# A change to a kernel

A Trainium2 kernel in raw Bass. Each change is traced through the code before it is run; then its result is given, and at the end why.

## The inputs

The reference program's inputs, by name, type and shape:

~~~text
x: float32 [64, 128, 128]
adj: float32 [128, 128]
L0_gnn_Wg0: float32 [128, 128]
L0_gnn_bg0: float32 [128]
L0_gnn_Wg1: float32 [128, 128]
L0_gnn_bg1: float32 [128]
L0_gnn_Wih: float32 [4, 512, 128]
L0_gnn_Whh: float32 [4, 512, 128]
L0_gnn_bih: float32 [4, 512]
L0_gnn_bhh: float32 [4, 512]
L1_gnn_W: float32 [128, 128]
L1_gnn_a: float32 [256, 1]
L2_gnn_Wqkv: float32 [128, 384]
L2_gnn_Wo: float32 [128, 128]
L3_gnn_W1: float32 [128, 128]
L3_gnn_b1: float32 [128]
L3_gnn_W2: float32 [128, 128]
L3_gnn_b2: float32 [128]
~~~

## The kernel

This version passes the check below. Parts that the changes do not touch are left out, as marked.

~~~python
from contextlib import ExitStack
import numpy as np
import concourse.bass as bass
from concourse import mybir
F32 = mybir.dt.float32
BF16 = mybir.dt.bfloat16
U32 = mybir.dt.uint32
ALU = mybir.AluOpType
ACT = mybir.ActivationFunctionType
AX = mybir.AxisListType
P = 128
B = 64
D = 128
GB = 4
NG = B // GB
W4 = GB * D
SKIPS = 4
ALPHA = 0.2
NEG = -1e30
EPS = 1e-5
BATCH = {1: 4, 2: 8, 3: 8, 4: 16}
STEPS = P - 2
POINTS = (32, 64, 64)
KB = 16
NB = P // 2 // KB
PACE = (5, 4, 4)
TWIST_PACE = 6
def ds(a, n):
    return slice(a, a + n)
def v4(t, s, f):
    return t[:, 0:s * 2 * f].rearrange("p (s c f) -> p s c f", s=s, c=2)
class Chain:
    def __init__(self, eng, sem, base=0):
        self.eng, self.sem, self.n = eng, sem, base
    def note(self, ins):
        self.n += 1
        ins.then_inc(self.sem, 1)
        return self.n
    def __call__(self, ins):
        self.eng.wait_ge(self.sem, self.note(ins))
STATS_AT = 0
PRE_AT = 6
FINISH_AT = 8
GRAPH_AT = 10
LSTM_AT = GRAPH_AT + 2 * NG + 1
def gates(s):
    return (0, 2, 1, 3) if s else (0, 2, 3)
class Unit:
    def __init__(self, p, it, s, h):
        self.p, self.it, self.s, self.h = p, it, s, h
        self.gb, self.nw = BATCH[p], P // p
        self.n = self.gb * self.nw
        self.b0 = (2 * it + h) * self.gb
# ... lines 54 to 80 left out
UNITS = timetable()
GATES_AT, PRODUCT_AT, FINISH_UNIT_AT = {}, {}, {}
# ... lines 83 to 87 left out
FIRST_MIXER_STEPS = max(STEPS, UNITS[-1].finish_at + 1)
N_GATES = UNITS[-1].k0 + len(gates(UNITS[-1].s))
HALVES = 2 * (NG + 1)
GAT_H, ATT_H = 0, HALVES + 2
N_HALVES = ATT_H + HALVES + 1
SLOTS = [("gat", k) for k in range(-1, NG + 1)] + [("root", 3)] + [("att", k) for k in range(-1, NG + 1)] + [("root", 4)]
def needs(slot):
    kind, k = slot
    if kind == "root":
        return (ATT_H if k == 3 else N_HALVES + 1) - 1
    h0 = GAT_H if kind == "gat" else ATT_H
    return h0 + (2 * k + 2 if k < NG else 2 * NG - 1)
def block_ends():
    ends, h = [], 0
    for ps in range(len(POINTS)):
        for b in range(NB):
            h += sum(1 for s in range(b * KB, (b + 1) * KB) if s % PACE[ps] == PACE[ps] - 1)
            ends.append(h)
        h += 2
    return ends
def slot_of_block(n):
    reach = block_ends()[n] + (0 if n % NB == NB - 1 else 2)
    return max(j for j in range(len(SLOTS)) if needs(SLOTS[j]) <= reach)
HIST_AFTER = max(j for j in range(len(SLOTS)) if needs(SLOTS[j]) <= block_ends()[NB - 1] + 2)
BLOCKS_AFTER = {}
for _n in range(len(POINTS) * NB):
    BLOCKS_AFTER.setdefault(slot_of_block(_n), []).append(_n)
def build(nc, A_, out_d):
    with ExitStack() as ctx:
        sb = lambda n, s, d=F32: ctx.enter_context(nc.sbuf_tensor(n, s, d))
        sem = lambda n: ctx.enter_context(nc.semaphore(n))
        sems = lambda names: [sem(n) for n in names.split()]
        bank = [ctx.enter_context(nc.psum_tensor(f"bank{i}", [P, 512], F32)) for i in range(8)]
        ident, low, upper, sub, ones, iota_f, limit_row = [sb(n, [P, P]) for n in "ident low upper sub ones iota_f limit_row".split()]
        identb = sb("identb", [P, P], BF16)
        half, grid, limit = sb("half", [P, 1]), sb("grid", [P, POINTS[0]]), sb("limit", [P, 1])
        adj, A, A1, Ln = [sb(n, [P, P]) for n in "adj A A1 Ln".split()]
        X3 = [sb(f"X3{i}", [P, 3]) for i in range(2)]
        sa, g2 = sb("sa", [P, 3]), sb("g2", [P, 2])
        V, GAM = sb("V", [P, P]), sb("GAM", [P, P])
        col = {n: sb("col_" + n, [P, 1]) for n in (
            "deg rowsum diag pos inv dinv root p nb den rec wn sg2 c u sgm mxe mxd mnd lo w cnt1 lam mn idx ss inr lmax sign gcol").split()}
        Nm, NT, XT, VT, D_, QT, TT_ = [sb(n, [P, P]) for n in "Nm NT XT VT D_ QT TT_".split()]
        W01, de, ne2p, eneg = sb("W01", [P, 2 * P]), sb("de", [P, 2 * P]), sb("ne2p", [P, P + 1]), sb("eneg", [P, P + 1])
        d2, n2 = sb("d2", [P, P // 2, 2]), sb("n2", [P, P // 2, 2])
# ... lines 133 to 138 left out
        en8, pc, qc, esg = sb("en8", [P, 8]), sb("pc", [P, 7]), sb("qc", [P, 7]), sb("esg", [P, 7])
        X, HT = sb("X", [P, B, D]), sb("HT", [P, B, P])
        adjT, wg0, wg1, w1T, w1, wo, l3w1, l3w2 = [sb(n, [P, P]) for n in "adjT wg0 wg1 w1T w1 wo l3w1 l3w2".split()]
        brow, rs4, bg4 = sb("brow", [1, 3, P]), sb("rs4", [1, GB, P]), sb("bg4", [1, GB, P])
        wih, whh = sb("wih", [P, SKIPS, 4, P]), sb("whh", [P, SKIPS, 4, P])
        bl, bias = sb("bl", [P, 2, SKIPS * 4]), sb("bias", [P, SKIPS * 4])
        avec, wa = sb("avec", [P, 2]), sb("wa", [P, 2])
# ... lines 146 to 150 left out
        T = [[sb(f"T{i}{k}", [P, W4]) for k in range(6)] for i in range(2)]
        sm = [sb(f"sm{i}", [P, 16]) for i in range(2)]
        G = [sb(f"G{i}", [P, 4, 512]) for i in range(2)]
        C = [sb(f"C{i}", [P, 512]) for i in range(2)]
        H = [sb(f"H{i}", [P, 512]) for i in range(2)]
        HTf = HT[:, :, :].rearrange("p b t -> p (b t)")
        DL = [g[:, :, :].rearrange("p a b -> p (a b)") for g in G]
        PB = [HTf[:, ds(2304 * i, 2304)] for i in range(2)]
        prod = HTf[:, ds(4608, 2048)]
        c_adj, x_in, w_in = sems("c_adj x_in w_in")
        out_done = [sem("out_done0"), sem("out_done1")]
        s_pool, s_const, identb_ready = sems("s_pool s_const identb_ready")
        deg_ps, dinv_in, dinv_rt, dinv_rep, ln_r, ln_t = sems("deg_ps dinv_in dinv_rt dinv_rep ln_r ln_t")
        x_ready, oh_ready, s_ready, gx_ready, sa_ready, root_ready, v_ready, vr_ready, p_ready, kk_ready, gam_ready, w_ready, wr_ready = sems(
            "x_ready oh_ready s_ready gx_ready sa_ready root_ready v_ready vr_ready p_ready kk_ready gam_ready w_ready wr_ready")
        td_in, td_rep, wy_ps, wy_sb, wy_v = sems("td_in td_rep wy_ps wy_sb wy_v")
        m_ready, dl_ready, p_done, pr_ready, sgn_ready, sum_ps, hist_in, hist_ps = sems(
            "m_ready dl_ready p_done pr_ready sgn_ready sum_ps hist_in hist_ps")
        lam_rdy, lam_ps, nrm_in, nrm_rt, z_rdy, z_ps, y_rdy, u_ps, u_sb = sems("lam_rdy lam_ps nrm_in nrm_rt z_rdy z_ps y_rdy u_ps u_sb")
        ch_e, ch_r, ch_n = sems("ch_e ch_r ch_n")
        stats_in, rstd_rt, ln_rdy, pre_pe, pre_sb = sems("stats_in rstd_rt ln_rdy pre_pe pre_sb")
        a_h, a_s0, a_u1, a_s1, a_h1, a_s2, a_u2, a_s3, a_out = [sem("a_" + n) for n in "h s0 u1 s1 h1 s2 u2 s3 out".split()]
        l_pe, l_act, l_ig, l_c, l_t, l_h = [sem("l_" + n) for n in "pe act ig c t h".split()]
        st_T, st_x = sem("st_T"), sem("st_x")
        g_h, g_T, g_hT, g_w, g_wh, g_m, g_e, g_PT, g_pT, g_o, g_x = [sem("g_" + n) for n in "h T hT w wh m e PT pT o x".split()]
        q_h, q_T, q_hT, q_g, q_gT, q_s, q_v, q_vs, q_m, q_e, q_PT, q_pT, q_o, q_x = [sem("q_" + n) for n in "h T hT g gT s v vs m e PT pT o x".split()]
        r_h, r_s0, r_a, r_s1, r_hid, r_s2, r_o2, r_s3, r_out = [sem("r_" + n) for n in "h s0 a s1 hid s2 o2 s3 out".split()]
        blk = ctx.enter_context(nc.Block())
        def half4(t):
            return t[:, :].rearrange("p (b d) -> p b d", b=GB)
        def gate_bank(k):
            return bank[2 + k % 6]
        @blk.sync
        def _(e):
            e.dma_start(adj[:, :], A_["adj"]).then_inc(c_adj, 16)
            for k in range(4):
                e.dma_start(X[:, ds(16 * k, 16), :], A_["x"][ds(16 * k, 16)].rearrange("b t d -> t b d")).then_inc(x_in, 16)
            for g in range(NG):
                e.wait_ge(r_out, g + 1)
                e.dma_start(out_d[ds(g * GB, GB)].rearrange("b t d -> t b d"), half4(T[g % 2][5])).then_inc(out_done[g % 2], 16)
            for s in out_done:
                e.wait_ge(s, 16 * NG // 2)
        @blk.gpsimd
        def _(e):
            e.memset(ones[:, :], 1.0).then_inc(s_pool, 1)
            e.memset(half[:, :], 0.5).then_inc(s_pool, 1)
            e.memset(V[:, STEPS:P], 0.0).then_inc(s_pool, 1)
            e.memset(GAM[:, STEPS:P], 0.0).then_inc(s_pool, 1)
            e.iota(iota_f[:, :], pattern=[[1, P]], base=0, channel_multiplier=0, allow_small_or_imprecise_dtypes=True).then_inc(s_pool, 1)
            e.iota(limit[:, :], pattern=[[0, 1]], base=-P, channel_multiplier=2, allow_small_or_imprecise_dtypes=True).then_inc(s_pool, 1)
            e.iota(limit_row[:, :], pattern=[[2, P]], base=-P, channel_multiplier=0, allow_small_or_imprecise_dtypes=True).then_inc(s_pool, 1)
            e.iota(grid[:, :], pattern=[[1, POINTS[0]]], base=0, channel_multiplier=POINTS[0], allow_small_or_imprecise_dtypes=True).then_inc(s_pool, 1)
            e.wait_ge(s_pool, 8)
            for t, op, base, cm, st in ((ident, ALU.is_equal, 0, 1, -1), (low, ALU.is_gt, 0, 1, -1), (upper, ALU.is_gt, 0, -1, 1), (sub, ALU.is_equal, -1, 1, -1)):
                e.affine_select(out=t[:, :], in_=ones[:, :], compare_op=op, fill=0.0, base=base, pattern=[[st, P]], channel_multiplier=cm).then_inc(s_const, 1)
            e.wait_ge(s_const, 4)
            e.tensor_copy(out=identb[:, :], in_=ident[:, :]).then_inc(identb_ready, 1)
            e.tensor_copy(out=X3[0][:, 1:2], in_=ident[:, 1:2]).then_inc(oh_ready, 1)
            e.wait_ge(dinv_in, 1)
            e.tensor_tensor(out=col["root"][:, :], in0=col["inv"][:, :], in1=half[:, :], op=ALU.pow).then_inc(dinv_rt, 1)
            e.wait_ge(dinv_rep, 1)
            for i in range(FIRST_MIXER_STEPS):
                if i < STEPS:
                    e.wait_ge(sa_ready, i + 1)
                    e.tensor_tensor(out=col["root"][:, :], in0=sa[:, 0:1], in1=half[:, :], op=ALU.pow).then_inc(root_ready, 1)
                if i < STEPS - 1:
                    e.wait_ge(gx_ready, i)
                    e.wait_ge(p_ready, i)
                    e.tensor_copy(out=X3[(i + 1) % 2][:, 1:2], in_=ident[:, ds(i + 2, 1)]).then_inc(oh_ready, 1)
                for x in PRODUCT_AT.get(i, []):
                    u, h, n = x.index, x.h, x.n
                    e.wait_ge(l_act, x.k0 + 2)
                    if u >= 2:
                        e.wait_ge(l_h, u - 1)
                    o = T[h][2] if x.s else C[h]
                    e.tensor_tensor(out=o[:, 0:n], in0=G[h][:, 0, 0:n], in1=G[h][:, 2, 0:n], op=ALU.mult).then_inc(l_ig, 1)
            for ps, f in enumerate(POINTS):
                def table(b):
                    n = ps * NB + b
                    if b == 0:
                        e.wait_ge(m_ready, ps + 1)
                    if n >= 2:
                        e.wait_ge(p_done, n - 1)
                    e.tensor_tensor(out=v4(DL[n % 2], KB, f), in0=M[:, 0:f].unsqueeze(1).unsqueeze(1).to_broadcast([P, KB, 2, f]),
                                    in1=d2[:, ds(b * KB, KB), :].unsqueeze(3).to_broadcast([P, KB, 2, f]), op=ALU.subtract).then_inc(dl_ready, 1)
                table(0)
                for b in range(NB):
                    if b < NB - 1:
                        table(b + 1)
                    n = ps * NB + b
                    e.wait_ge(p_done, n + 1)
                    if n:
                        e.wait_ge(sgn_ready, n)
                    pb = v4(PB[n % 2], KB + 2, f)
                    pr = v4(prod, KB, f)
                    if b < NB - 1:
                        e.tensor_tensor(out=pr, in0=pb[:, 1:KB + 1], in1=pb[:, 2:KB + 2], op=ALU.mult).then_inc(pr_ready, 1)
                    else:
                        e.tensor_tensor(out=pr[:, 0:KB - 1], in0=pb[:, 1:KB], in1=pb[:, 2:KB + 1], op=ALU.mult).then_inc(pr_ready, 1)
                        e.tensor_tensor(out=pr[:, KB - 1, 0], in0=pb[:, KB, 0], in1=pb[:, KB + 1, 0], op=ALU.mult).then_inc(pr_ready, 1)
            e.wait_ge(nrm_in, 1)
            e.tensor_tensor(out=col["root"][:, :], in0=col["inr"][:, :], in1=half[:, :], op=ALU.pow).then_inc(nrm_rt, 1)
        @blk.scalar
        def _(e):
# ... lines 255 to 266 left out
            def ln(g, done):
                for b in range(g * GB, (g + 1) * GB):
                    i = e.activation(T[g % 2][0][:, ds(b % GB * D, D)], X[:, b, :], ACT.Relu, bias=nbias[:, b:b + 1], scale=rstd[:, b:b + 1])
                i.then_inc(done, 1)
            def copy(dst, src, done):
                e.copy(out=dst[:, :], in_=src[:, :]).then_inc(done, 1)
            def root(n):
                e.wait_ge(stats_in, n)
                e.activation(rootv[:, :], var[:, :], ACT.Sqrt).then_inc(rstd_rt, 1)
            for i in range(FIRST_MIXER_STEPS):
# ... lines 277 to 281 left out
                if 0 <= g < NG and not odd:
                    e.wait_ge(a_s0, g + 1)
                    copy(T[g % 2][1], bank[2], a_u1)
                elif 0 <= g < NG:
                    if g + 1 < NG:
                        ln(g + 1, a_h)
                    e.wait_ge(a_s2, g + 1)
                    copy(T[g % 2][3], bank[4], a_u2)
                if i in FINISH_UNIT_AT:
# ... lines 291 to 337 left out
            for it in range(NG // 2):
# ... lines 339 to 344 left out
                for g in pair:
                    e.wait_ge(r_s1, g + 1)
                    e.activation(T[g % 2][2][:, :], bank[4 * (g % 2) + 1][:, :], ACT.Relu, bias=l3b1[:, 0:1]).then_inc(r_hid, 1)
        @blk.tensor
        def _(e):
            bc = lambda v: v.to_broadcast([P, P])
            mm = lambda out, l, r, start=True, stop=True: e.matmul(out, l, r, start=start, stop=stop)
            def each(dst, lhs, rhs, start=True):
                for b in range(GB):
                    i = mm(dst[:, ds(b * P, P)], lhs(b), rhs(b), start=start, stop=start or b == GB - 1)
                return i
            def turn(dst, src):
                for b in range(GB):
                    i = e.transpose(dst[:, ds(b * P, P)], src[:, ds(b * P, P)], ident[:, :])
                return i
            part = lambda t: (lambda b: t[:, ds(b * P, P)])
            whole = lambda t: (lambda b: t[:, :])
            e.wait_ge(c_adj, 16)
            e.wait_ge(s_const, 4)
            mm(bank[0][:, 0:1], adj[:, :], ones[:, 0:1]).then_inc(deg_ps, 1)
            e.wait_ge(dinv_rep, 1)
            mm(bank[1][:, 0:P], bc(col["dinv"][:, 0:1]), ident[:, :]).then_inc(dinv_rep, 1)
            e.wait_ge(ln_r, 1)
            e.transpose(bank[0][:, 0:P], Ln[:, :], ident[:, :]).then_inc(ln_t, 1)
            def one_off():
                e.wait_ge(w_in, 16 * 18)
                mm(bank[2][0:1, 0:P], ones[:, 0:1], adjT[:, :]).then_inc(pre_pe, 1)
                mm(bank[3][:, 0:2], w1T[:, :], avec[:, :]).then_inc(pre_pe, 1)
                mm(bank[4][:, 0:P], qkvT[:, 0, :], qkvT[:, 1, :]).then_inc(pre_pe, 1)
                mm(bank[5][:, 0:P], qkvT[:, 2, :], wo[:, :]).then_inc(pre_pe, 1)
                mm(bank[6][:, 0:P], ones[0:1, :], b2r[0:1, :]).then_inc(pre_pe, 1)
            def window(w):
                i, place = divmod(w, 3)
                g, odd = divmod(i - GRAPH_AT, 2)
                if i == PRE_AT and place == 0:
                    one_off()
                if 0 <= g < NG and not odd and place == 0:
                    if g == 0:
                        e.wait_ge(pre_sb, 7)
                    e.wait_ge(a_h, g + 1)
                    each(bank[2], part(T[g % 2][0]), whole(adjT)).then_inc(a_s0, 1)
                if 0 <= g - 1 < NG and not odd and place == 1:
                    g = g - 1
                    e.wait_ge(a_u2, g + 1)
                    e.wait_ge(a_out, g)
                    mm(bank[5][:, :], brow[0:1, 1, :], rs4[0:1, :, :], stop=False)
                    mm(bank[5][:, :], wg1[:, :], T[g % 2][3][:, :], start=False).then_inc(a_s3, 1)
                    g = g + 1
                if 0 <= g < NG and not odd and place == 2:
                    e.wait_ge(a_u1, g + 1)
                    mm(bank[3][:, :], brow[0:1, 2, :], bg4[0:1, :, :], stop=False)
                    each(bank[3], part(T[g % 2][1]), whole(wg0), start=False).then_inc(a_s1, 1)
                if 0 <= g < NG and odd and place == 1:
                    e.wait_ge(a_h1, g + 1)
                    each(bank[4], part(T[g % 2][2]), whole(adjT)).then_inc(a_s2, 1)
                for x, q in GATES_AT.get(w, []):
                    gate, k, n, h = gates(x.s)[q], x.k0 + q, x.n, x.h
                    if k == 0:
                        e.wait_ge(a_out, NG)
                    if q == 0 and x.needs is not None:
                        e.wait_ge(l_h, x.needs + 1)
                    if q == 0 and x.s:
                        e.wait_ge(l_h, x.index - 1)
                    if k >= 6:
                        e.wait_ge(l_act, k - 5)
                    o = gate_bank(k)[:, 0:n]
                    xs = HT[:, ds(x.b0, x.gb), x.s:x.s + (x.nw - 1) * x.p + 1:x.p]
                    i = mm(o.rearrange("p (b w) -> p b w", b=x.gb), wih[:, x.p - 1, gate, :], xs, stop=(x.s == 0))
                    if x.s:
                        i = mm(o, whh[:, x.p - 1, gate, :], H[h][:, 0:n], start=False)
                    i.then_inc(l_pe, 1)
            for i in range(FIRST_MIXER_STEPS):
                if i < STEPS:
                    xi = X3[i % 2]
                    e.wait_ge(x_ready, 2 * i + 2)
                    e.wait_ge(oh_ready, i + 1)
                    mm(bank[0][:, 0:3], bc(xi[:, 0:1]), xi[:, 0:3]).then_inc(s_ready, 1)
                    mm(bank[1][:, 0:2], A[:, :], xi[:, 0:2]).then_inc(gx_ready, 1)
                window(3 * i)
                if i < STEPS:
                    v = V[:, i:i + 1]
                    e.wait_ge(v_ready, i + 1)
                    mm(bank[0][:, ds(P, P)], bc(v), ident[:, :]).then_inc(vr_ready, 1)
                    e.wait_ge(p_ready, i + 1)
                    mm(bank[0][:, 4:5], bc(v), col["p"][:, :]).then_inc(kk_ready, 1)
                window(3 * i + 1)
                if i < STEPS:
                    e.wait_ge(w_ready, i + 1)
                    mm(bank[1][:, ds(P, P)], bc(col["wn"][:, 0:1]), ident[:, :]).then_inc(wr_ready, 1)
                window(3 * i + 2)
            e.wait_ge(l_h, len(UNITS))
            e.wait_ge(td_in, 2)
            mm(bank[3][:, 0:2 * P], ones[:, :], W01[:, :]).then_inc(td_rep, 1)
            mm(bank[0][:, 0:P], V[:, :], V[:, :]).then_inc(wy_ps, 1)
            e.transpose(bank[1][:, 0:P], V[:, :], ident[:, :]).then_inc(wy_ps, 1)
            def residual_turns(k):
                for g in range(3 * k, min(3 * k + 3, NG)):
                    if g >= 4:
                        e.wait_ge(st_x, g - 3)
                    for b in range(GB):
                        t = e.transpose(bank[4 + g % 4][:, ds(b * P, P)], HT[:, g * GB + b, :], ident[:, :])
                    t.then_inc(st_T, 1)
# ... lines 447 to 530 left out
        def _(e):
            c = lambda n: col[n][:, :]
            TT = lambda o, a, b, op: e.tensor_tensor(out=o, in0=a, in1=b, op=op)
            STT = lambda o, a, s, b, o0, o1: e.scalar_tensor_tensor(out=o, in0=a, scalar=s, in1=b, op0=o0, op1=o1)
            TS = lambda o, a, s1, s2, o0, o1=None: e.tensor_scalar(o, a, s1, s2, o0, *([o1] if o1 else []))
            link = Chain(e, ch_e)
            net = Chain(e, ch_n)
            def rows(b):
                return e.bn_stats(out=stat[:, b, :], in_=X[:, b, :])
            def stats_1():
                net(TT(mean[:, :], stat[:, :, 1], stat[:, :, 4], ALU.add))
                net(TT(dm[:, :], stat[:, :, 1], stat[:, :, 4], ALU.subtract))
                net(TT(var[:, :], stat[:, :, 2], stat[:, :, 5], ALU.add))
                net(TS(var[:, :], var[:, :], 1.0 / D, EPS, ALU.mult, ALU.add))
                net(TT(dm[:, :], dm[:, :], dm[:, :], ALU.mult))
                net(STT(var[:, :], dm[:, :], 0.25, var[:, :], ALU.mult, ALU.add))
                e.reciprocal(out=var[:, :], in_=var[:, :]).then_inc(stats_in, 1)
            def stats_2(n):
                e.wait_ge(rstd_rt, n)
                net(e.reciprocal(out=dm[:, :], in_=rootv[:, :]))
                net(TT(dm[:, :], dm[:, :], var[:, :], ALU.mult))
                net(TT(dm[:, :], dm[:, :], rootv[:, :], ALU.add))
                net(TS(rstd[:, :], dm[:, :], 0.5, None, ALU.mult))
                STT(nbias[:, :], mean[:, :], -0.5, rstd[:, :], ALU.mult, ALU.mult).then_inc(ln_rdy, 1)
            def one_off():
                net(TS(gmask[:, :], adj[:, :], 0.0, NEG, ALU.is_equal, ALU.mult))
                net(TS(cmask[:, :], upper[:, :], NEG, None, ALU.mult))
                net(TT(sq[:, :], ones[:, :], upper[:, :], ALU.subtract))
                net(TT(sq[:, :], sq[:, :], adj[:, :], ALU.mult))
                net(TT(cmask[:, :], cmask[:, :], sq[:, :], ALU.add))
                e.wait_ge(w_in, 16 * 18)
                net(TT(bias[:, :], bl[:, 0, :], bl[:, 1, :], ALU.add))
                e.wait_ge(pre_pe, 5)
                e.tensor_copy(out=brow[0:1, 2, :], in_=bank[2][0:1, 0:P]).then_inc(pre_sb, 1)
                e.tensor_copy(out=wa[:, :], in_=bank[3][:, 0:2]).then_inc(pre_sb, 1)
                e.tensor_copy(out=mqk[:, :], in_=bank[4][:, 0:P]).then_inc(pre_sb, 1)
                e.tensor_copy(out=wvo[:, :], in_=bank[5][:, 0:P]).then_inc(pre_sb, 1)
                e.tensor_copy(out=b2rep[:, :], in_=bank[6][:, 0:P]).then_inc(pre_sb, 1)
                e.wait_ge(pre_sb, 5)
                e.tensor_copy(out=rs4[:, :, :], in_=brow[0:1, 2:3, :].to_broadcast([1, GB, P])).then_inc(pre_sb, 1)
                e.tensor_copy(out=bg4[:, :, :], in_=brow[0:1, 0:1, :].to_broadcast([1, GB, P])).then_inc(pre_sb, 1)
            def first_mixer(i, place):
                g, odd = divmod(i - GRAPH_AT, 2)
                j = i - STATS_AT
                if place == 0 and 0 <= j < 8:
                    e.wait_ge(x_in, 64)
                    for b in range(8 * j, 8 * j + 8):
                        r = rows(b)
                    net(r)
                if place == 0 and i == PRE_AT + 1:
                    one_off()
                if place == 0 and i == FINISH_AT:
                    stats_1()
                if place == 2 and i == FINISH_AT:
                    stats_2(1)
                if place == 0 and odd and 0 <= g < NG:
                    e.wait_ge(a_s1, g + 1)
                    TS(T[g % 2][2][:, :], bank[3][:, :], 0.0, None, ALU.max).then_inc(a_h1, 1)
                if place == 2 and not odd and 0 <= g - 1 < NG:
                    e.wait_ge(a_s3, g)
                    TS(HT[:, ds((g - 1) * GB, GB), :].rearrange("p b d -> p (b d)"), bank[5][:, :], 0.0, None, ALU.max).then_inc(a_out, 1)
                if i in FINISH_UNIT_AT:
                    x = FINISH_UNIT_AT[i]
                    u, h, n = x.index, x.h, x.n
                    if place == 0 and x.s:
                        e.wait_ge(l_act, x.k0 + 3)
                        net(TT(C[h][:, 0:n], G[h][:, 1, 0:n], C[h][:, 0:n], ALU.mult))
                    if place == 1 and x.s:
                        e.wait_ge(l_ig, u + 1)
                        TT(C[h][:, 0:n], C[h][:, 0:n], T[h][2][:, 0:n], ALU.add).then_inc(l_c, 1)
                    if place == 2:
                        e.wait_ge(l_t, u + 1)
                        v3 = lambda a: a.rearrange("p (b w) -> p b w", b=x.gb)
                        o = v3(H[h][:, 0:n]) if x.s < x.p - 1 else HT[:, ds(x.b0, x.gb), x.p - 1:x.p - 1 + (x.nw - 1) * x.p + 1:x.p]
                        TT(o, v3(G[h][:, 3, 0:n]), v3(T[h][3][:, 0:n]), ALU.mult).then_inc(l_h, 1)
            def residual(g):
                e.wait_ge(st_T, g + 1)
                xg = X[:, ds(g * GB, GB), :]
                TT(xg, half4(bank[4 + g % 4]), xg, ALU.add).then_inc(st_x, 1)
                e.wait_ge(st_x, g + 1)
                for b in range(g * GB, (g + 1) * GB):
                    r = rows(b)
                net(r)
# ... lines 614 to 626 left out
            def gat_scores(g):
                t, bk, m = T[g % 2], bank[3 * (g % 2):], sm[g % 2]
                e.wait_ge(g_w, g + 1)
                net(e.tensor_copy(out=m[:, 0:GB], in_=bk[0][:, 0:GB]))
                for b in range(GB):
                    i = STT(t[3][:, ds(b * P, P)], bk[2][:, ds(b * P, P)], m[:, b:b + 1], gmask[:, :], ALU.add, ALU.add)
                net(i)
                net(STT(t[3][:, :], t[3][:, :], ALPHA, t[3][:, :], ALU.mult, ALU.max))
                e.tensor_reduce(out=m[:, 4:8], in_=half4(t[3]), axis=AX.X, op=ALU.max, negate=True).then_inc(g_m, 1)
            def att_scores(g):
                t, bk, m = T[g % 2], bank[3 * (g % 2):], sm[g % 2]
                e.wait_ge(q_v, g + 1)
                e.tensor_copy(out=H[g % 2][:, :], in_=bk[0][:, :]).then_inc(q_vs, 1)
                e.wait_ge(q_s, g + 1)
                net(STT(half4(t[3]), half4(bk[2]), float(D) ** -0.5, cmask[:, :].unsqueeze(1).to_broadcast([P, GB, P]), ALU.mult, ALU.add))
                e.tensor_reduce(out=m[:, 4:8], in_=half4(t[3]), axis=AX.X, op=ALU.max, negate=True).then_inc(q_m, 1)
# ... lines 643 to 666 left out
            link(e.tensor_tensor_reduce(out=A1[:, :], in0=adj[:, :], in1=ident[:, :], scale=1.0, scalar=0.0, op0=ALU.mult, op1=ALU.add, accum_out=c("diag")))
# ... lines 668 to 671 left out
            link(TS(c("inv"), c("deg"), 1e-30, None, ALU.max))
            e.reciprocal(out=c("inv"), in_=c("inv")).then_inc(dinv_in, 1)
            e.wait_ge(dinv_rt, 1)
            TT(c("dinv"), c("root"), c("pos"), ALU.mult).then_inc(dinv_rep, 1)
            e.wait_ge(dinv_rep, 2)
            link(STT(A1[:, :], ident[:, :], c("deg"), adj[:, :], ALU.mult, ALU.subtract))
            STT(Ln[:, :], A1[:, :], c("dinv"), bank[1][:, 0:P], ALU.mult, ALU.mult).then_inc(ln_r, 1)
            e.wait_ge(ln_t, 1)
            e.wait_ge(ln_r, 1)
            link(TT(A1[:, :], bank[0][:, 0:P], Ln[:, :], ALU.add))
            link(TS(A[:, :], A1[:, :], 0.5, None, ALU.mult))
            for i in range(FIRST_MIXER_STEPS):
                hh = i < STEPS
                if hh:
                    xi, v, gam = X3[i % 2], V[:, i:i + 1], GAM[:, i:i + 1]
                    TT(xi[:, 0:1], A[:, i:i + 1], low[:, i:i + 1], ALU.mult).then_inc(x_ready, 1)
                    TT(xi[:, 2:3], A[:, i:i + 1], low[:, i + 1:i + 2], ALU.mult).then_inc(x_ready, 1)
                first_mixer(i, 0)
                if hh:
                    e.wait_ge(s_ready, i + 1)
                    e.tensor_copy(out=sa[:, :], in_=bank[0][:, 0:3]).then_inc(sa_ready, 1)
                    e.wait_ge(sa_ready, i + 1)
                    link(TS(c("sg2"), sa[:, 1:2], 0.0, 2.0, ALU.is_ge, ALU.mult))
                    e.wait_ge(gx_ready, i + 1)
                    link(e.tensor_copy(out=g2[:, :], in_=bank[1][:, 0:2]))
                first_mixer(i, 1)
                if hh:
                    e.wait_ge(root_ready, i + 1)
                    link(STT(c("nb"), c("sg2"), 1.0, c("root"), ALU.subtract, ALU.mult))
                    STT(v, xi[:, 1:2], c("nb"), xi[:, 0:1], ALU.mult, ALU.add).then_inc(v_ready, 1)
                    STT(c("p"), g2[:, 1:2], c("nb"), g2[:, 0:1], ALU.mult, ALU.add).then_inc(p_ready, 1)
                    link(STT(c("den"), sa[:, 1:2], c("nb"), sa[:, 0:1], ALU.mult, ALU.add))
                    link(TS(c("den"), c("den"), 1e-30, None, ALU.max))
                    link(e.reciprocal(out=c("rec"), in_=c("den")))
                    STT(gam, sa[:, 2:3], 0.0, c("rec"), ALU.is_gt, ALU.mult).then_inc(gam_ready, 1)
                    e.wait_ge(kk_ready, i + 1)
                    e.wait_ge(gam_ready, i + 1)
                    link(TS(c("c"), bank[0][:, 4:5], gam, -0.5, ALU.mult, ALU.mult))
                    link(STT(c("u"), v, c("c"), c("p"), ALU.mult, ALU.add))
                    TS(c("wn"), c("u"), gam, -1.0, ALU.mult, ALU.mult).then_inc(w_ready, 1)
                    e.wait_ge(w_ready, i + 1)
                    e.wait_ge(vr_ready, i + 1)
                    link(STT(A1[:, :], bank[0][:, ds(P, P)], c("wn"), A[:, :], ALU.mult, ALU.add))
                first_mixer(i, 2)
                if hh:
                    e.wait_ge(wr_ready, i + 1)
                    link(STT(A[:, :], bank[1][:, ds(P, P)], v, A1[:, :], ALU.mult, ALU.add))
            TT(W01[:, 0:P], A[:, :], ident[:, :], ALU.mult).then_inc(td_in, 1)
            TT(W01[:, P:2 * P], A[:, :], sub[:, :], ALU.mult).then_inc(td_in, 1)
            e.wait_ge(td_rep, 1)
# ... lines 722 to 754 left out
            link(e.tensor_reduce(out=c("mxe"), in_=ee, axis=AX.X, op=ALU.max, apply_absolute_value=True))
            link(e.tensor_reduce(out=c("mxd"), in_=d, axis=AX.X, op=ALU.max))
            link(e.tensor_reduce(out=c("mnd"), in_=d, axis=AX.X, op=ALU.min))
# ... lines 758 to 761 left out
            link(e.tensor_scalar(c("sgm").bitcast(U32), c("w").bitcast(U32), 0x7f800000, 0x7f000000, ALU.bitwise_and, ALU.bitwise_xor))
# ... lines 763 to 828 left out
                    link(e.tensor_copy(out=c("cnt1"), in_=bank[6][:, 0:1]))
                else:
                    link(TS(red[:, 0:f], cnt[:, 0:f], limit[:, :], None, ALU.is_le))
                    link(e.tensor_reduce(out=c("cnt1"), in_=red[:, 0:f], axis=AX.X, op=ALU.add))
# ... lines 833 to 858 left out
            link(e.tensor_reduce(out=c("mn"), in_=gq[:, :], axis=AX.X, op=ALU.min))
            link(TS(msk[:, :], gq[:, :], c("mn"), None, ALU.is_le))
            link(STT(msk[:, :], msk[:, :], -1000.0, iota_f[:, :], ALU.mult, ALU.add))
            link(e.tensor_reduce(out=c("idx"), in_=msk[:, :], axis=AX.X, op=ALU.min))
# ... lines 863 to 870 left out
            link(e.tensor_tensor_reduce(out=sq[:, :], in0=zb[:, :], in1=zb[:, :], scale=1.0, scalar=0.0, op0=ALU.mult, op1=ALU.add, accum_out=c("ss")))
# ... lines 872 to 878 left out
            link(e.tensor_reduce(out=c("lmax"), in_=bank[6][:, 0:P], axis=AX.X, op=ALU.max, apply_absolute_value=True))
# ... lines 880 to 923 left out
def kernel(x, adj, L0_gnn_Wg0, L0_gnn_bg0, L0_gnn_Wg1, L0_gnn_bg1, L0_gnn_Wih, L0_gnn_Whh, L0_gnn_bih, L0_gnn_bhh,
# ... lines 925 to 939 left out
    A_ = {n: nc.dram_tensor(f"in_{n}", a.shape, F32, kind="ExternalInput").ap() for n, a in arrays.items()}
    out_d = nc.dram_tensor("out_x", (B, P, D), F32, kind="ExternalOutput").ap()
# ... lines 942 to 945 left out
~~~

## The check

Each version is built for the chip and then run in the instruction-level simulator with its race detector on. The run must end, and the outputs must be finite and agree with the reference within bounds. A version can fail by a data race, a semaphore race, a deadlock, NaN or inf, wrong values, a read of memory that it has not written, or a refusal by the build. The simulator fills memory that was never written with NaN and refuses most reads of bytes that still belong to an earlier tile.

## Change 1, to the kernel above

~~~diff
--- before.py
+++ after.py
@@ -123,10 +123,11 @@
         half, grid, limit = sb("half", [P, 1]), sb("grid", [P, POINTS[0]]), sb("limit", [P, 1])
         adj, A, A1, Ln = [sb(n, [P, P]) for n in "adj A A1 Ln".split()]
         X3 = [sb(f"X3{i}", [P, 3]) for i in range(2)]
+        vm, xm, xc = sb("vm", [P, 2]), sb("xm", [P, 2]), sb("xc", [P, 1])
         sa, g2 = sb("sa", [P, 3]), sb("g2", [P, 2])
         V, GAM = sb("V", [P, P]), sb("GAM", [P, P])
         col = {n: sb("col_" + n, [P, 1]) for n in (
-            "deg rowsum diag pos inv dinv root p nb den rec wn sg2 c u sgm mxe mxd mnd lo w cnt1 lam mn idx ss inr lmax sign gcol").split()}
+            "deg rowsum diag pos inv dinv root p nb den rec wn sg2 s0 c gv gp sgm mxe mxd mnd lo w cnt1 lam mn idx ss inr lmax sign gcol").split()}
         Nm, NT, XT, VT, D_, QT, TT_ = [sb(n, [P, P]) for n in "Nm NT XT VT D_ QT TT_".split()]
         W01, de, ne2p, eneg = sb("W01", [P, 2 * P]), sb("de", [P, 2 * P]), sb("ne2p", [P, P + 1]), sb("eneg", [P, P + 1])
         d2, n2 = sb("d2", [P, P // 2, 2]), sb("n2", [P, P // 2, 2])
@@ -139,7 +140,7 @@
         en8, pc, qc, esg = sb("en8", [P, 8]), sb("pc", [P, 7]), sb("qc", [P, 7]), sb("esg", [P, 7])
         X, HT = sb("X", [P, B, D]), sb("HT", [P, B, P])
         adjT, wg0, wg1, w1T, w1, wo, l3w1, l3w2 = [sb(n, [P, P]) for n in "adjT wg0 wg1 w1T w1 wo l3w1 l3w2".split()]
-        brow, rs4, bg4 = sb("brow", [1, 3, P]), sb("rs4", [1, GB, P]), sb("bg4", [1, GB, P])
+        brow, bias0, bias1 = sb("brow", [1, 3, P]), sb("bias0", [P, P]), sb("bias1", [P, P])
         wih, whh = sb("wih", [P, SKIPS, 4, P]), sb("whh", [P, SKIPS, 4, P])
         bl, bias = sb("bl", [P, 2, SKIPS * 4]), sb("bias", [P, SKIPS * 4])
         avec, wa = sb("avec", [P, 2]), sb("wa", [P, 2])
@@ -157,19 +158,20 @@
         DL = [g[:, :, :].rearrange("p a b -> p (a b)") for g in G]
         PB = [HTf[:, ds(2304 * i, 2304)] for i in range(2)]
         prod = HTf[:, ds(4608, 2048)]
-        c_adj, x_in, w_in = sems("c_adj x_in w_in")
+        c_adj, w_in = sems("c_adj w_in")
+        x_in = [sem(f"x_in{k}") for k in range(4)]
         out_done = [sem("out_done0"), sem("out_done1")]
         s_pool, s_const, identb_ready = sems("s_pool s_const identb_ready")
         deg_ps, dinv_in, dinv_rt, dinv_rep, ln_r, ln_t = sems("deg_ps dinv_in dinv_rt dinv_rep ln_r ln_t")
-        x_ready, oh_ready, s_ready, gx_ready, sa_ready, root_ready, v_ready, vr_ready, p_ready, kk_ready, gam_ready, w_ready, wr_ready = sems(
-            "x_ready oh_ready s_ready gx_ready sa_ready root_ready v_ready vr_ready p_ready kk_ready gam_ready w_ready wr_ready")
+        x_ready, a_ready, oh_ready, s_ready, gx_ready, sa_ready, root_ready, v_ready, vr_ready, p_ready, kk_ready, gam_ready, w_ready, wr_ready = sems(
+            "x_ready a_ready oh_ready s_ready gx_ready sa_ready root_ready v_ready vr_ready p_ready kk_ready gam_ready w_ready wr_ready")
         td_in, td_rep, wy_ps, wy_sb, wy_v = sems("td_in td_rep wy_ps wy_sb wy_v")
         m_ready, dl_ready, p_done, pr_ready, sgn_ready, sum_ps, hist_in, hist_ps = sems(
             "m_ready dl_ready p_done pr_ready sgn_ready sum_ps hist_in hist_ps")
         lam_rdy, lam_ps, nrm_in, nrm_rt, z_rdy, z_ps, y_rdy, u_ps, u_sb = sems("lam_rdy lam_ps nrm_in nrm_rt z_rdy z_ps y_rdy u_ps u_sb")
         ch_e, ch_r, ch_n = sems("ch_e ch_r ch_n")
         stats_in, rstd_rt, ln_rdy, pre_pe, pre_sb = sems("stats_in rstd_rt ln_rdy pre_pe pre_sb")
-        a_h, a_s0, a_u1, a_s1, a_h1, a_s2, a_u2, a_s3, a_out = [sem("a_" + n) for n in "h s0 u1 s1 h1 s2 u2 s3 out".split()]
+        a_h, a_s0, a_u1, a_s1, a_b0, a_h1, a_s2, a_u2, a_s3, a_b1, a_out = [sem("a_" + n) for n in "h s0 u1 s1 b0 h1 s2 u2 s3 b1 out".split()]
         l_pe, l_act, l_ig, l_c, l_t, l_h = [sem("l_" + n) for n in "pe act ig c t h".split()]
         st_T, st_x = sem("st_T"), sem("st_x")
         g_h, g_T, g_hT, g_w, g_wh, g_m, g_e, g_PT, g_pT, g_o, g_x = [sem("g_" + n) for n in "h T hT w wh m e PT pT o x".split()]
@@ -184,7 +186,7 @@
         def _(e):
             e.dma_start(adj[:, :], A_["adj"]).then_inc(c_adj, 16)
             for k in range(4):
-                e.dma_start(X[:, ds(16 * k, 16), :], A_["x"][ds(16 * k, 16)].rearrange("b t d -> t b d")).then_inc(x_in, 16)
+                e.dma_start(X[:, ds(16 * k, 16), :], A_["x"][ds(16 * k, 16)].rearrange("b t d -> t b d")).then_inc(x_in[k], 16)
             for g in range(NG):
                 e.wait_ge(r_out, g + 1)
                 e.dma_start(out_d[ds(g * GB, GB)].rearrange("b t d -> t b d"), half4(T[g % 2][5])).then_inc(out_done[g % 2], 16)
@@ -205,7 +207,7 @@
                 e.affine_select(out=t[:, :], in_=ones[:, :], compare_op=op, fill=0.0, base=base, pattern=[[st, P]], channel_multiplier=cm).then_inc(s_const, 1)
             e.wait_ge(s_const, 4)
             e.tensor_copy(out=identb[:, :], in_=ident[:, :]).then_inc(identb_ready, 1)
-            e.tensor_copy(out=X3[0][:, 1:2], in_=ident[:, 1:2]).then_inc(oh_ready, 1)
+            e.tensor_copy(out=X3[0][:, 2:3], in_=ident[:, 1:2]).then_inc(oh_ready, 1)
             e.wait_ge(dinv_in, 1)
             e.tensor_tensor(out=col["root"][:, :], in0=col["inv"][:, :], in1=half[:, :], op=ALU.pow).then_inc(dinv_rt, 1)
             e.wait_ge(dinv_rep, 1)
@@ -216,7 +218,7 @@
                 if i < STEPS - 1:
                     e.wait_ge(gx_ready, i)
                     e.wait_ge(p_ready, i)
-                    e.tensor_copy(out=X3[(i + 1) % 2][:, 1:2], in_=ident[:, ds(i + 2, 1)]).then_inc(oh_ready, 1)
+                    e.tensor_copy(out=X3[(i + 1) % 2][:, 2:3], in_=ident[:, ds(i + 2, 1)]).then_inc(oh_ready, 1)
                 for x in PRODUCT_AT.get(i, []):
                     u, h, n = x.index, x.h, x.n
                     e.wait_ge(l_act, x.k0 + 2)
@@ -282,7 +284,12 @@
                 if 0 <= g < NG and not odd:
                     e.wait_ge(a_s0, g + 1)
                     copy(T[g % 2][1], bank[2], a_u1)
-                elif 0 <= g < NG:
+                if 1 <= g <= NG and not odd:
+                    e.wait_ge(a_b1, g)
+                    e.activation(HT[:, ds((g - 1) * GB, GB), :].rearrange("p b d -> p (b d)"), T[(g - 1) % 2][4][:, :], ACT.Relu).then_inc(a_out, 1)
+                if 0 <= g < NG and odd:
+                    e.wait_ge(a_b0, g + 1)
+                    e.activation(T[g % 2][2][:, :], T[g % 2][5][:, :], ACT.Relu).then_inc(a_h1, 1)
                     if g + 1 < NG:
                         ln(g + 1, a_h)
                     e.wait_ge(a_s2, g + 1)
@@ -349,9 +356,9 @@
         def _(e):
             bc = lambda v: v.to_broadcast([P, P])
             mm = lambda out, l, r, start=True, stop=True: e.matmul(out, l, r, start=start, stop=stop)
-            def each(dst, lhs, rhs, start=True):
+            def each(dst, lhs, rhs):
                 for b in range(GB):
-                    i = mm(dst[:, ds(b * P, P)], lhs(b), rhs(b), start=start, stop=start or b == GB - 1)
+                    i = mm(dst[:, ds(b * P, P)], lhs(b), rhs(b))
                 return i
             def turn(dst, src):
                 for b in range(GB):
@@ -373,30 +380,30 @@
                 mm(bank[4][:, 0:P], qkvT[:, 0, :], qkvT[:, 1, :]).then_inc(pre_pe, 1)
                 mm(bank[5][:, 0:P], qkvT[:, 2, :], wo[:, :]).then_inc(pre_pe, 1)
                 mm(bank[6][:, 0:P], ones[0:1, :], b2r[0:1, :]).then_inc(pre_pe, 1)
+                e.wait_ge(pre_sb, 5)
+                mm(bank[3][:, ds(P, P)], brow[0:1, 2, :], brow[0:1, 0, :]).then_inc(pre_pe, 1)
+                mm(bank[4][:, ds(P, P)], brow[0:1, 1, :], brow[0:1, 2, :]).then_inc(pre_pe, 1)
             def window(w):
                 i, place = divmod(w, 3)
                 g, odd = divmod(i - GRAPH_AT, 2)
                 if i == PRE_AT and place == 0:
                     one_off()
-                if 0 <= g < NG and not odd and place == 0:
+                if not 0 <= g < NG:
+                    pass
+                elif not odd and place == 0:
                     if g == 0:
                         e.wait_ge(pre_sb, 7)
                     e.wait_ge(a_h, g + 1)
                     each(bank[2], part(T[g % 2][0]), whole(adjT)).then_inc(a_s0, 1)
-                if 0 <= g - 1 < NG and not odd and place == 1:
-                    g = g - 1
-                    e.wait_ge(a_u2, g + 1)
-                    e.wait_ge(a_out, g)
-                    mm(bank[5][:, :], brow[0:1, 1, :], rs4[0:1, :, :], stop=False)
-                    mm(bank[5][:, :], wg1[:, :], T[g % 2][3][:, :], start=False).then_inc(a_s3, 1)
-                    g = g + 1
-                if 0 <= g < NG and not odd and place == 2:
+                elif not odd and place == 2:
                     e.wait_ge(a_u1, g + 1)
-                    mm(bank[3][:, :], brow[0:1, 2, :], bg4[0:1, :, :], stop=False)
-                    each(bank[3], part(T[g % 2][1]), whole(wg0), start=False).then_inc(a_s1, 1)
-                if 0 <= g < NG and odd and place == 1:
+                    each(bank[3], part(T[g % 2][1]), whole(wg0)).then_inc(a_s1, 1)
+                elif odd and place == 1:
                     e.wait_ge(a_h1, g + 1)
                     each(bank[4], part(T[g % 2][2]), whole(adjT)).then_inc(a_s2, 1)
+                elif odd and place == 2:
+                    e.wait_ge(a_u2, g + 1)
+                    mm(bank[5][:, :], wg1[:, :], T[g % 2][3][:, :]).then_inc(a_s3, 1)
                 for x, q in GATES_AT.get(w, []):
                     gate, k, n, h = gates(x.s)[q], x.k0 + q, x.n, x.h
                     if k == 0:
@@ -416,17 +423,18 @@
             for i in range(FIRST_MIXER_STEPS):
                 if i < STEPS:
                     xi = X3[i % 2]
-                    e.wait_ge(x_ready, 2 * i + 2)
+                    e.wait_ge(x_ready, i + 1)
                     e.wait_ge(oh_ready, i + 1)
                     mm(bank[0][:, 0:3], bc(xi[:, 0:1]), xi[:, 0:3]).then_inc(s_ready, 1)
-                    mm(bank[1][:, 0:2], A[:, :], xi[:, 0:2]).then_inc(gx_ready, 1)
+                    e.wait_ge(a_ready, i + 1)
+                    mm(bank[1][:, 0:2], A[:, :], xi[:, 0:3:2]).then_inc(gx_ready, 1)
                 window(3 * i)
                 if i < STEPS:
                     v = V[:, i:i + 1]
                     e.wait_ge(v_ready, i + 1)
-                    mm(bank[0][:, ds(P, P)], bc(v), ident[:, :]).then_inc(vr_ready, 1)
                     e.wait_ge(p_ready, i + 1)
                     mm(bank[0][:, 4:5], bc(v), col["p"][:, :]).then_inc(kk_ready, 1)
+                    mm(bank[0][:, ds(P, P)], bc(v), ident[:, :]).then_inc(vr_ready, 1)
                 window(3 * i + 1)
                 if i < STEPS:
                     e.wait_ge(w_ready, i + 1)
@@ -566,15 +574,15 @@
                 e.tensor_copy(out=mqk[:, :], in_=bank[4][:, 0:P]).then_inc(pre_sb, 1)
                 e.tensor_copy(out=wvo[:, :], in_=bank[5][:, 0:P]).then_inc(pre_sb, 1)
                 e.tensor_copy(out=b2rep[:, :], in_=bank[6][:, 0:P]).then_inc(pre_sb, 1)
-                e.wait_ge(pre_sb, 5)
-                e.tensor_copy(out=rs4[:, :, :], in_=brow[0:1, 2:3, :].to_broadcast([1, GB, P])).then_inc(pre_sb, 1)
-                e.tensor_copy(out=bg4[:, :, :], in_=brow[0:1, 0:1, :].to_broadcast([1, GB, P])).then_inc(pre_sb, 1)
+                e.wait_ge(pre_pe, 7)
+                e.tensor_copy(out=bias0[:, :], in_=bank[3][:, ds(P, P)]).then_inc(pre_sb, 1)
+                e.tensor_copy(out=bias1[:, :], in_=bank[4][:, ds(P, P)]).then_inc(pre_sb, 1)
             def first_mixer(i, place):
                 g, odd = divmod(i - GRAPH_AT, 2)
                 j = i - STATS_AT
-                if place == 0 and 0 <= j < 8:
-                    e.wait_ge(x_in, 64)
-                    for b in range(8 * j, 8 * j + 8):
+                if 0 <= j < 8:
+                    e.wait_ge(x_in[j // 2], 16)
+                    for b in range(8 * j + (0, 4, 6)[place], 8 * j + (4, 6, 8)[place]):
                         r = rows(b)
                     net(r)
                 if place == 0 and i == PRE_AT + 1:
@@ -585,10 +593,10 @@
                     stats_2(1)
                 if place == 0 and odd and 0 <= g < NG:
                     e.wait_ge(a_s1, g + 1)
-                    TS(T[g % 2][2][:, :], bank[3][:, :], 0.0, None, ALU.max).then_inc(a_h1, 1)
-                if place == 2 and not odd and 0 <= g - 1 < NG:
+                    TT(half4(T[g % 2][5]), half4(bank[3]), bias0[:, :].unsqueeze(1).to_broadcast([P, GB, P]), ALU.add).then_inc(a_b0, 1)
+                if place == 0 and not odd and 0 <= g - 1 < NG:
                     e.wait_ge(a_s3, g)
-                    TS(HT[:, ds((g - 1) * GB, GB), :].rearrange("p b d -> p (b d)"), bank[5][:, :], 0.0, None, ALU.max).then_inc(a_out, 1)
+                    TT(half4(T[(g - 1) % 2][4]), half4(bank[5]), bias1[:, :].unsqueeze(1).to_broadcast([P, GB, P]), ALU.add).then_inc(a_b1, 1)
                 if i in FINISH_UNIT_AT:
                     x = FINISH_UNIT_AT[i]
                     u, h, n = x.index, x.h, x.n
@@ -679,43 +687,53 @@
             e.wait_ge(ln_t, 1)
             e.wait_ge(ln_r, 1)
             link(TT(A1[:, :], bank[0][:, 0:P], Ln[:, :], ALU.add))
-            link(TS(A[:, :], A1[:, :], 0.5, None, ALU.mult))
+            TS(A[:, :], A1[:, :], 0.5, None, ALU.mult).then_inc(a_ready, 1)
+            e.wait_ge(a_ready, 1)
+            TT(X3[0][:, 0:2], A[:, 0:1].to_broadcast([P, 2]), low[:, 0:2], ALU.mult).then_inc(x_ready, 1)
             for i in range(FIRST_MIXER_STEPS):
                 hh = i < STEPS
+                first_mixer(i, 0)
                 if hh:
                     xi, v, gam = X3[i % 2], V[:, i:i + 1], GAM[:, i:i + 1]
-                    TT(xi[:, 0:1], A[:, i:i + 1], low[:, i:i + 1], ALU.mult).then_inc(x_ready, 1)
-                    TT(xi[:, 2:3], A[:, i:i + 1], low[:, i + 1:i + 2], ALU.mult).then_inc(x_ready, 1)
-                first_mixer(i, 0)
-                if hh:
                     e.wait_ge(s_ready, i + 1)
                     e.tensor_copy(out=sa[:, :], in_=bank[0][:, 0:3]).then_inc(sa_ready, 1)
                     e.wait_ge(sa_ready, i + 1)
-                    link(TS(c("sg2"), sa[:, 1:2], 0.0, 2.0, ALU.is_ge, ALU.mult))
+                    link.note(TS(c("sg2"), sa[:, 2:3], 0.0, 2.0, ALU.is_ge, ALU.mult))
+                    link(TS(c("s0"), sa[:, 0:1], 1e-30, None, ALU.max))
                     e.wait_ge(gx_ready, i + 1)
                     link(e.tensor_copy(out=g2[:, :], in_=bank[1][:, 0:2]))
                 first_mixer(i, 1)
                 if hh:
                     e.wait_ge(root_ready, i + 1)
                     link(STT(c("nb"), c("sg2"), 1.0, c("root"), ALU.subtract, ALU.mult))
-                    STT(v, xi[:, 1:2], c("nb"), xi[:, 0:1], ALU.mult, ALU.add).then_inc(v_ready, 1)
+                    STT(v, xi[:, 2:3], c("nb"), xi[:, 0:1], ALU.mult, ALU.add).then_inc(v_ready, 1)
                     STT(c("p"), g2[:, 1:2], c("nb"), g2[:, 0:1], ALU.mult, ALU.add).then_inc(p_ready, 1)
-                    link(STT(c("den"), sa[:, 1:2], c("nb"), sa[:, 0:1], ALU.mult, ALU.add))
-                    link(TS(c("den"), c("den"), 1e-30, None, ALU.max))
+                    link(STT(c("den"), sa[:, 2:3], c("nb"), c("s0"), ALU.mult, ALU.add))
                     link(e.reciprocal(out=c("rec"), in_=c("den")))
-                    STT(gam, sa[:, 2:3], 0.0, c("rec"), ALU.is_gt, ALU.mult).then_inc(gam_ready, 1)
+                    STT(gam, sa[:, 1:2], 0.0, c("rec"), ALU.is_gt, ALU.mult).then_inc(gam_ready, 1)
+                    e.wait_ge(gam_ready, i + 1)
+                    link.note(TS(c("gv"), v, gam, -1.0, ALU.mult, ALU.mult))
+                    link.note(TS(c("gp"), c("p"), gam, -1.0, ALU.mult, ALU.mult))
                     e.wait_ge(kk_ready, i + 1)
-                    e.wait_ge(gam_ready, i + 1)
                     link(TS(c("c"), bank[0][:, 4:5], gam, -0.5, ALU.mult, ALU.mult))
-                    link(STT(c("u"), v, c("c"), c("p"), ALU.mult, ALU.add))
-                    TS(c("wn"), c("u"), gam, -1.0, ALU.mult, ALU.mult).then_inc(w_ready, 1)
+                    STT(c("wn"), c("gv"), c("c"), c("gp"), ALU.mult, ALU.add).then_inc(w_ready, 1)
+                    k = link.note(TT(vm[:, :], v.to_broadcast([P, 2]), low[:, i + 1:i + 3] if i < P - 3 else low[:, i + 1:i + 2].to_broadcast([P, 2]), ALU.mult))
                     e.wait_ge(w_ready, i + 1)
                     e.wait_ge(vr_ready, i + 1)
-                    link(STT(A1[:, :], bank[0][:, ds(P, P)], c("wn"), A[:, :], ALU.mult, ALU.add))
+                    k = link.note(STT(xc[:, :], bank[0][:, P + i + 1:P + i + 2], c("wn"), A[:, i + 1:i + 2], ALU.mult, ALU.add))
+                    ka = link.note(STT(A1[:, :], bank[0][:, ds(P, P)], c("wn"), A[:, :], ALU.mult, ALU.add))
+                    if i < STEPS - 1:
+                        e.wait_ge(ch_e, k)
+                        link(TT(xm[:, :], xc[:, :].to_broadcast([P, 2]), low[:, i + 1:i + 3], ALU.mult))
                 first_mixer(i, 2)
                 if hh:
                     e.wait_ge(wr_ready, i + 1)
-                    link(STT(A[:, :], bank[1][:, ds(P, P)], v, A1[:, :], ALU.mult, ALU.add))
+                    if i < STEPS - 1:
+                        STT(X3[(i + 1) % 2][:, 0:2], vm[:, :], bank[1][:, P + i + 1:P + i + 2], xm[:, :], ALU.mult, ALU.add).then_inc(x_ready, 1)
+                    else:
+                        e.wait_ge(ch_e, ka)
+                    STT(A[:, :], bank[1][:, ds(P, P)], v, A1[:, :], ALU.mult, ALU.add).then_inc(a_ready, 1)
+                    e.wait_ge(a_ready, i + 2)
             TT(W01[:, 0:P], A[:, :], ident[:, :], ALU.mult).then_inc(td_in, 1)
             TT(W01[:, P:2 * P], A[:, :], sub[:, :], ALU.mult).then_inc(td_in, 1)
             e.wait_ge(td_rep, 1)
~~~

### Trace

1. The hunks in order.
   - Buffers vm, xm, xc are added. The columns s0, gv, gp replace u. bias0 and bias1 ([P, P]) replace rs4 and bg4.
   - x_in becomes four semaphores; a_ready, a_b0 and a_b1 are new.
   - Sync: each X load increments its own x_in[k].
   - Pool: the one-hot column moves from X3 column 1 to column 2.
   - Scalar: two Relu activations write HT and T[2], incrementing a_out and a_h1.
   - Tensor: each() loses its start argument. one_off gains a wait on pre_sb and two matmuls into banks 3 and 4, columns 128 to 255. In window, the bias matmuls go and s3 moves to the odd step. The step loop waits on x_ready at i+1 and on a_ready, and kk now precedes vr in bank 0.
   - Vector: bias copies wait for pre_pe 7, the statistics are split over three places, bias adds replace the max operations, and the Householder step is reworked.

2. X loads. Load k covers batches 16k to 16k+15. The vector's trip j reads 8j to 8j+7 after `e.wait_ge(x_in[j // 2], 16)`: j=0 and 1 use load 0, j=7 uses load 3 (batches 56 to 63). The places take 4, 2 and 2 rows, so all eight are covered. One DMA per semaphore means 16 is its full count.

3. X3 contents. Columns 0 and 1 are first written by `TT(X3[0][:, 0:2], A[:, 0:1].to_broadcast([P, 2]), low[:, 0:2], ALU.mult)` after a_ready 1, and column 2 by Pool's oh_ready 1. PE at i=0 waits for x_ready 1 and oh_ready 1. Step i then raises x_ready to i+2, which PE at i+1 needs. The last production is at i=124 and gives 126, matching PE's wait at i=125. `low[:, i + 1:i + 3]` ends at column 126 for i=124 and stays in bounds; i=125 takes the broadcast form.

4. Is X3 overwritten while still read? At step i the vector writes the tile read at step i-1, and it has waited for s_ready i and gx_ready i, so PE's reads are over. Pool's column 2 write follows gx_ready i and sa_ready i+1. The latter comes after the vector's kk_ready wait of step i-1, which PE raised after v_ready i. The reads are closed by that chain.

5. A and its new semaphore. The initial A gives a_ready 1, and step i gives i+2. PE's gx at step i waits for i+1. The vector overwrites A after gx_ready i+1, and reads A1 after the `link(TT(xm...` wait, whose count exceeds ka. At i=125 `e.wait_ge(ch_e, ka)` does that work. For `k`, the later assignment to xc's count also covers vm, since the vector engine is strict FIFO. These counts agree.

6. The scalar operand `bank[1][:, P + i + 1:P + i + 2]` lies in PSUM, while vm and xm lie in SBUF. The Trainium skill's PSUM page excludes pointer scalars from the limit of one PSUM tensor input, so that limit is kept.

7. Bank 0 order. PE now issues kk, then `mm(bank[0][:, ds(P, P)], bc(v), ident[:, :]).then_inc(vr_ready, 1)`. The vector reads `bank[0][:, 4:5]` after kk_ready alone, and waits on vr_ready only later. Is anything ordering that read with the vr write? Nothing printed is. The columns are disjoint (4 against 128 to 255), but the bank and quadrants are the same; the Trainium skill's PSUM page says such a pair collides if simultaneous. From i=0 this is a possible bank conflict. It depends on overlap in time, or on a detector that treats the whole bank as one object. The old order put vr before kk, so kk_ready covered it.

8. PE one_off. It runs in window(18), which is i=6, place 0, because `if i == PRE_AT and place == 0` and PRE_AT is 6. PE has issued s and gx of step 6 by then. It issues five matmuls (pre_pe 5), then reaches `e.wait_ge(pre_sb, 5)`.
   Who raises pre_sb? The vector's one_off has five copies before its own `e.wait_ge(pre_pe, 7)` and two after, seven in all, which is the total that PE awaits at g=0.
   Inside the two one_off bodies alone the exchange resolves: 5, then 5, then 7, then 7. The question is when the vector enters its own.

9. The vector calls it under `if place == 0 and i == PRE_AT + 1`, so at i=7. At i=6 it passes first_mixer(6, 0), which does only statistics rows 48 to 51, then s_ready 7 and gx_ready 7, both issued by PE before window(18). It goes on through root_ready 7, v, p, den, rec, gam, gv and gp, and reaches `e.wait_ge(kk_ready, i + 1)`, that is kk_ready 7.
   PE's seventh kk is issued after window(18) returns, and window(18) is held at pre_sb 5. That needs the vector at step 7. PE therefore waits for the vector, and the vector waits for PE.
   Pool is no escape: it next needs sa_ready 8. The seven printed vector increments already make up pre_sb's total, with no sign of another source. The old one_off on PE had no wait after its matmuls, so PE could run on to step 6's kk.

10. Remaining places, briefly. bias0 and bias1 have shape [P, P]; each one-partition product of brow rows 2 and 0, or 1 and 2, gives the outer product needed for the bias. Bank 3 and 4 rewrites follow pre_sb 5, after the old contents were copied. For the mixer's last group, HT is written at i=42 (g=NG, even), the condition `1 <= g <= NG` matching the vector's bias add. PE waits a_out NG before the gates. T[4] and T[5] are free in the first mixer as far as the printed lines show. s3's wait on a_u2 is kept. The dropped a_out wait before bank 5 is followed by a chain: the scalar's a_b1 wait precedes its later a_u2 for the next group.

11. Two faults stand. Step 7's bank conflict could appear from i=0, but it needs overlap or a bank-wide detector rule. Step 9's cycle is certain on every schedule at i=6, with PE stuck at pre_sb 5 and the vector at kk_ready 7. The expected outcome is a hang; a bank conflict report is the main alternative.

Verdict before the run: it deadlocks (chance of passing: 2 in 100).

### Result

The version failed with a data race.

~~~text
PsumBankConflict: PSUM bank conflict (core 0): DVE READ(bank0) and the earlier PE WRITE(bank0) both use PSUM bank 0, partitions 0-31, and nothing orders them: the earlier instruction is PE instruction #7 and engine DVE is only synchronized with PE instructions through #6.
Prior Instruction I-2619 :  PE Matmult out=[dt.float32@bank0_set+128:[[512, 128], [1, 128]]] in=[dt.float32@ident_set:[[128, 128], [1, 128]], dt.float32@V_set:[[128, 128], [0, 128]]] start_tensor_calc=True stop_tensor_calc=True tile_size=(128, 128) tile_position=(0, 0)  update:S[vr_ready]++1
Current Instruction I-6337 : DVE TensorScalarPtr wait:S[kk_ready]>=1 out=[dt.float32@col_c_set:[[1, 128], [1, 1]]] in=[dt.float32@bank0_set+4:[[512, 128], [1, 1]], dt.float32@GAM_set:[[128, 128], [1, 1]], -0.5] op0=AluOpType.mult reverse0=False op1=AluOpType.mult reverse1=False apply_transpose=False is_tensor_scalar_addr=False is_scalar_tensor_tensor=False is_tensor_tensor_scan=False negate_second_output=False  update:S[ch_e]++1
Prior Instruction Traceback:
  File 
~~~

## Trying a fix

Step 7 found it: PE #7, the `vr_ready` matmul, writes bank0; the vector's `c` read waits only for `kk_ready>=1`, synchronized through #6. The repair puts vr before kk again. Step 9's cycle between `pre_sb` 5 and `kk_ready` 7 also needs the vector's `one_off` at `PRE_AT`.

~~~diff
--- before.py
+++ after.py
@@ -433,7 +433,7 @@
                     v = V[:, i:i + 1]
                     e.wait_ge(v_ready, i + 1)
+                    mm(bank[0][:, ds(P, P)], bc(v), ident[:, :]).then_inc(vr_ready, 1)
                     e.wait_ge(p_ready, i + 1)
                     mm(bank[0][:, 4:5], bc(v), col["p"][:, :]).then_inc(kk_ready, 1)
-                    mm(bank[0][:, ds(P, P)], bc(v), ident[:, :]).then_inc(vr_ready, 1)
                 window(3 * i + 1)
                 if i < STEPS:
@@ -586,5 +586,5 @@
                         r = rows(b)
                     net(r)
-                if place == 0 and i == PRE_AT + 1:
+                if place == 0 and i == PRE_AT:
                     one_off()
                 if place == 0 and i == FINISH_AT:
~~~

With vr first, `kk_ready` covers both bank 0 writes before the vector reads. At step 6 the vector enters `one_off` before it needs `s_ready` 7, and PE already has x_ready 7 and a_ready 7, so the counts pass as 5, 5, 7, 7 without a cycle. The remaining risk is a later race in the reworked `ch_e` counts or the first mixer, likely in lines left out; the printed chains appear closed. Chance of passing: 82 in 100.

The patched version passed the check.

The run confirms that the patched version, not run on a chip, passes with both hunks together. Neither was tested alone, and no run showed the cycle. The order hunk cures the conflict; it gives up issuing kk ahead of vr. The other starts the vector's `one_off` a step earlier. "also needs" is too strong: by the printed code, moving PE's `e.wait_ge(pre_sb, 5)` and its two matmuls to window(20) or window(21) would break the cycle too. At window(19) the vector would still be held at `wr_ready` 7.

## Why change 1 failed

TensorE and VectorE must not meet in one PSUM bank and quadrant, even at disjoint columns: the Trainium skill's PSUM page says so. Before the change vr was issued ahead of kk, and matmuls complete in program order, so the reader's one wait covered both writes. On a chip, where vr overlaps the read, that page gives `PSUM_COLLISION`, and the read can return wrong data (not run).

The trace in hindsight. Step 7 found the exact pair and the missing order, but called it "a possible bank conflict" that "depends on overlap in time, or on a detector that treats the whole bank as one object". The second of these conditions holds: the check's detector reports the pair at disjoint columns because "nothing orders them", so overlap is not needed. Step 11 is the false step: it left that open, ranked the conflict below the cycle and expected a hang. The pair arises at i=0, six steps before the cycle can stop anything, so it is met first.

Step 9's cycle holds by the code, though no run reached it, since the conflict came earlier; it would hang a chip too. The patched version lacks it: the vector enters `one_off` at i=6, place 0, before it waits for anything that PE issues after window(18).

To carry over. When two TensorE writes to one PSUM bank swap order, check, for each quadrant that they share with a reader on another engine, that what the reader waits on still covers the last of them (its own semaphore or a later matmul's does), or that the later write is itself ordered after the read. Rank such an unordered pair by the step where it first occurs, ahead of a deadlock reached only at a later step.
